# A change to a kernel

A Trainium2 kernel in raw Bass. Each change is traced through the code before it is run; then its result is given, and at the end why.

## The inputs

The reference program's inputs, by name, type and shape:

~~~text
x: float32 [64, 64, 256]
cond_8: float32 [64, 8]
L0_cond_W_base: float32 [256, 256]
L0_cond_b_base: float32 [256]
L0_cond_As: float32 [8, 16, 256]
L0_cond_Bs: float32 [8, 256, 16]
L0_ffn_gate_w: float32 [8, 256]
L0_ffn_w_gate: float32 [8, 256, 352]
L0_ffn_w_up: float32 [8, 256, 352]
L0_ffn_w_down: float32 [8, 352, 256]
L0_ffn_sw_gate: float32 [256, 704]
L0_ffn_sw_up: float32 [256, 704]
L0_ffn_sw_down: float32 [704, 256]
~~~

## The kernel

This version passes the check below. Parts that the changes do not touch are left out, as marked.

~~~python
from contextlib import ExitStack
import concourse.bass as bass
from concourse import mybir
F32 = mybir.dt.float32
F32R = mybir.dt.float32r
BF16 = mybir.dt.bfloat16
F16 = mybir.dt.float16
U16 = mybir.dt.uint16
I32 = mybir.dt.int32
ALU = mybir.AluOpType
ACT = mybir.ActivationFunctionType
AX = mybir.AxisListType
P = 128
TOPK = 2
LORA_SCALING = 2.0
ROUTED_SCALE = 2.5
def adaln_moe(nc, x, cond, w_base, b_base, lora_a, lora_b, gate_w, w_gate, w_up, w_down,
              sw_gate, sw_up, sw_down, out):
    NB, SEQ, D = x.shape
    E, RANK, _ = lora_a.shape
    F = w_gate.shape[2]
    FS = sw_gate.shape[1]
    T = NB * SEQ
    NT = T // P
# ... lines 25 to 27 left out
    FULL = F // P
    REST = F - FULL * P
    FC = FULL + 1
    NBLK = (TOPK * T + E * (P - 1)) // P
    NBLKP = NBLK + NBLK % 2
    GT = 512
    TG = GT // P
    NG = T // GT
# ... lines 36 to 38 left out
    NC = SFULL + 1
    SW = 2 * FS
    NPG = 5
    NPRE = NPG * NC
    UE = NPRE
    UP = NPRE + NBLK
    TURN = 12
    WARM = 14
# ... lines 47 to 60 stand in the diff
        def sem(name):
            return ctx.enter_context(nc.semaphore(name))
        bank = [ctx.enter_context(nc.psum_tensor(f"bank{i}", [P, 512], F32)) for i in range(8)]
        ident = sb("ident", [P, P])
# ... lines 65 to 70 stand in the diff
        with ExitStack() as own:
            sg_own = sb("sg_own", [P, K, SW], F32, own)
            sd_own = sb("sd_own", [P, NC, D], F32, own)
        sg_l = sb("sg_l", [P, K, SW], F32R)
        sd_l = sb("sd_l", [P, NC, D], F32R)
        xs_h = [sb("xs_h1", [P, K, GT], F32R)]
        with ExitStack() as own:
            xs_w = [sb("xs_w1", [P, K, GT], F32, own)]
        xs_l = [sb("xs_l1", [P, K, GT], F32R)]
        raw = sb("raw", [P, 2 * K, GT], U16)
        with ExitStack() as proj:
            xt_h = [sb(f"xt_h{i}", [P, K, GT], F32R, proj) for i in range(2)]
            xt_l = [sb(f"xt_l{i}", [P, K, GT], F32R, proj) for i in range(2)]
            x1_half = [sb(f"x1_half{i}", [P, TG, 2 * D], U16, proj) for i in range(2)]
        gt_h = [sb(f"gt_h{i}", [P, GT], F32R) for i in range(2)]
        gt_l = [sb(f"gt_l{i}", [P, GT], F32R) for i in range(2)]
# ... lines 87 to 102 stand in the diff
        with ExitStack() as own:
            rt_w = [sb(f"rt_w{i}", [P, D], F32, own) for i in range(2)]
        rt_l = [sb(f"rt_l{i}", [P, D], F32R) for i in range(2)]
        y_sb = sb("y_sb", [P, TG, D])
        GU, DN = K * 2 * F, FC * D
        REC = GU + DN
        HI, LO = 0, E * REC
        PAD = NT // 2
        R3 = [P, NT, E]
        def inside(what, at, shapes):
            with ExitStack() as own:
                sb(f"pad_{what}", [P, at], F32, own)
                return [sb(name, shape, dt, own) for name, shape, dt in shapes]
        w_own = inside("own", LO, [(f"w_own{e}", [P, REC], F32) for e in range(E)])
        xin0, xin1, x1_0, x1_1 = inside("a", HI + 4 * REC, [
            (f"{n}{i}", [P, TG, d], F32) for n, d in (("xin", D), ("x1_", DX)) for i in range(2)])
# ... lines 119 to 124 left out
        assert 2 * TG * (D + DX) + 32 <= 2 * REC
        assert 2 * GT + 2 * K * (ER + DX) + 3 * DX + NB + 96 <= 2 * REC
# ... lines 127 to 130 left out
        tri, ones, step128, upto, iota_pad, iota_blk, down_e, mark, upto0, upto1, pos = inside("d", LO + 6 * REC, [
            ("tri", [P, P], BF16), ("ones", [P, P], BF16), ("step128", [P, NT], F32), ("upto", [P, E, E], F32),
            ("iota_pad", [P, PADS], F32), ("iota_blk", [P, NBLKP], F32), ("down_e", [P, E], F32),
            ("mark", [P, PAD + NT + 1, E], BF16), ("upto_tile0", [P, PAD + NT, E], BF16),
            ("upto_tile1", [P, PAD + NT, E], BF16), ("pos", R3, F32)])
        upto_tile = [upto0, upto1]
        assert 2 * K * GT <= REC
        assert NT * E + 2 * P + NT + E * E + NBLKP + E + (PAD + NT + 1) * E * 3 // 2 + 112 <= REC
# ... lines 139 to 141 left out
        prob, prob2, tmp, hot0, hot1 = inside("f", HI + 7 * REC, [
            ("prob", R3, F32), ("prob2", R3, F32), ("tmp", R3, BF16), ("hot0", R3, BF16), ("hot1", R3, BF16)])
        hot = [hot0, hot1]
        red, ee, bend, bbase, tokens_to, pad_cmp, pads_f, slot_f, blk_cmp, blk_ef = inside("g", LO + 7 * REC, [
            ("red", [P, NT], F32), ("ee", [P, E, E], F32), ("bend", [P, E], F32), ("bbase", [P, E], F32),
            ("tokens_to", [P, E], F32), ("pad_cmp", [P, PADS, E], F32), ("pads_f", [P, PADS], F32),
            ("slot_f", [P, TOPK, NT], F32), ("blk_cmp", [1, NBLKP, E], BF16), ("blk_ef", [1, NBLKP], F32)])
        with ExitStack() as own:
            raw_p = sb("raw_p", [P, 2 * K, GT], U16, own)
            xs_h.append(sb("xs_h2", [P, K, GT], F32R, own))
            with ExitStack() as whole:
                xs_w.append(sb("xs_w2", [P, K, GT], F32, whole))
            xs_l.append(sb("xs_l2", [P, K, GT], F32R, own))
            acc = [sb(f"acc{j}", [P, TG, D], F32, own) for j in range(NG)]
            pick = [[sb(f"pick{c}_{j}", [P, TG, D], F32, own) for j in range(NG)] for c in range(TOPK)]
        assert K * GT * 3 + NG * 3 * TG * D <= 2 * E * REC
        w_all = sb("w_all", [P, 2, E, REC], F32R)
        s_ident, s_const = sem("s_ident"), sem("s_const")
        s_dg, s_da, s_dw, s_db, s_dc, s_dbias, s_dcond = (sem(f"s_d{n}") for n in ("g", "a", "w", "b", "c", "bias", "cond"))
        s_gT, s_aT, s_cT, s_fold = sem("s_gT"), sem("s_aT"), sem("s_cT"), sem("s_fold")
        s_cond, s_gate, s_ath, s_atl, s_wer = (sem(f"s_{n}") for n in ("cond", "gate", "ath", "atl", "wer"))
        s_wah, s_wal, s_bh, s_bl, s_bg = (sem(f"s_{n}") for n in ("wah", "wal", "bh", "bl", "bg"))
        s_xin = [sem(f"s_xin{i}") for i in range(2)]
        s_tx, s_txh, s_txl = sem("s_tx"), sem("s_txh"), sem("s_txl")
        s_H, s_hw, s_hwh, s_hwl = sem("s_H"), sem("s_hw"), sem("s_hwh"), sem("s_hwl")
        s_p, s_x1, s_half = sem("s_p"), sem("s_x1"), sem("s_half")
        s_x1st = [sem(f"s_x1st{i}") for i in range(2)]
        s_sraw = [sem(f"s_sraw{i}") for i in range(K + 1)]
        s_shi, s_slo = sem("s_shi"), sem("s_slo")
        s_wraw = [sem(f"s_wraw{n}") for n in range(E)]
        s_whi, s_wlo = sem("s_whi"), sem("s_wlo")
        s_pool = sem("s_pool")
        s_raw, s_word, s_xsh, s_xsl = sem("s_raw"), sem("s_word"), sem("s_xsh"), sem("s_xsl")
        s_G, s_U, s_act, s_g, s_gh, s_gl = (sem(f"s_{n}") for n in ("G", "U", "act", "mul", "gh", "gl"))
        s_D, s_first, s_fin = sem("s_D"), sem("s_first"), sem("s_fin")
        s_res, s_base = sem("s_res"), sem("s_base")
# ... lines 178 to 186 stand in the diff
        s_y = sem("s_y")
        s_sc = [sem(f"s_sc{i}") for i in range(4)]
        s_acc = [sem(f"s_acc{j}") for j in range(NG)]
        s_mix, s_emix, s_out = sem("s_mix"), sem("s_emix"), sem("s_out")
        block = ctx.enter_context(nc.Block())
        TX, MAIN, HB = bank[0:2], [bank[2], bank[3], bank[4], bank[6]], bank[5]
        G_B, U_B, Y_B = [bank[0], bank[2]], [bank[1], bank[3]], bank[4:6]
        RANK_B = bank[6]
        NB_AT = (NT + 1) * E
        PC_AT = NB_AT + E
        IOTA_AT = PC_AT + E
        assert IOTA_AT + NBLKP <= 512
# ... lines 199 to 203 left out
        def n_up(u):
            if u < NPRE:
# ... lines 206 to 223 left out
        def routed_part(e, i):
            lo, rows_of = ((0, P), (2 * F, P), (GU, P), (GU + FULL * D, REST))[i]
            hi = (2 * F, 4 * F, GU + FULL * D, REC)[i]
            return (w_own[e][0:rows_of, lo:hi], w_all[0:rows_of, 0, e, lo:hi], w_all[0:rows_of, 1, e, lo:hi])
# ... lines 228 to 236 stand in the diff
                if i >= 2:
                    sp.wait_ge(s_tx, 2 * (i - 1))
                sp.dma_start(xin[i % 2][:], x_rows[i * GT:(i + 1) * GT, :].rearrange("(t p) d -> p t d", p=P)
                             ).then_inc(s_xin[i % 2], 16)
# ... lines 241 to 251 left out
            def load_expert(e):
                for w, c in ((w_gate, 0), (w_up, F)):
                    sp.dma_start(w_own[e][:, 0:GU].rearrange("p (k f) -> p k f", k=K)[:, :, c:c + F],
# ... lines 255 to 258 left out
                sp.dma_start(dn[0:REST, FULL, :], w_down[e][FULL * P:F, :]).then_inc(s_wraw[e], 16)
            def store_x1(i):
                sp.wait_ge(s_half, 2 * (i + 1))
                sp.dma_start(x1_dram[i * GT:(i + 1) * GT, :].rearrange("(t p) d -> p t d", p=P), x1_half[i % 2][:]
                             ).then_inc(s_x1st[i % 2], 16)
            def load_raw(j, to):
                sp.wait_ge(s_x1st[j % 2], 16 * (j // 2 + 1))
# ... lines 266 to 277 stand in the diff
                sp.dma_start_transpose(turned[i % 4][:], slot_dram[i * P:(i + 1) * P, 0:2 * D]).then_inc(s_turn[i % 4], 16)
            load_x(0)
            sp.dma_start(base_raw[:], w_base.rearrange("(k p) c -> p k c", p=P)).then_inc(s_dw, 16)
            sp.dma_start(g_raw[:], gate_w).then_inc(s_dg, 16)
            sp.dma_start(b_row[:], b_base.rearrange("(k p) -> k p", p=P)).then_inc(s_dc, 16)
            sp.dma_start(bias[:, 0:D], b_base.rearrange("(a o) -> a o", a=1).broadcast_to([P, D])).then_inc(s_dbias, 16)
# ... lines 284 to 286 left out
            for i in range(NG):
                if i + 3 < NG:
# ... lines 289 to 295 left out
                if i == 3:
                    load_raw(0, raw)
                if i == NG - 1:
                    load_raw(1, raw)
                store_x1(i)
            def load_res(j):
                if j >= 1:
                    sp.wait_ge(s_base, 16 * j)
                sp.dma_start(y_sb[:], x_rows[j * GT:(j + 1) * GT, :].rearrange("(t p) d -> p t d", p=P)).then_inc(s_res, 16)
            def store_base(j):
                sp.wait_ge(s_fin, 2 * (j + 1))
                sp.dma_start(base_dram[j * GT:(j + 1) * GT, :].rearrange("(t p) d -> p t d", p=P), y_sb[:]).then_inc(s_base, 16)
            load_expert(2)
            sp.wait_ge(s_exp_in, NG)
# ... lines 310 to 346 stand in the diff
                sp.dma_start(acc[j][:], start[j * GT:(j + 1) * GT, :].rearrange("(t p) d -> p t d", p=P)).then_inc(s_acc[j], 16)
                for c in range(TOPK):
                    r = c * T + j * GT
                    sp.dma_start(pick[c][j][:], y_dram[r:r + GT, :].rearrange("(t p) d -> p t d", p=P)).then_inc(s_acc[j], 16)
# ... lines 351 to 356 left out
            def store_early(j):
                sp.wait_ge(s_emix, TOPK * TG * (j + 1))
# ... lines 359 to 361 left out
            load_raw(NPG + 1, raw_p)
            for i in range(4):
                sp.wait_ge(s_sc[i], 16 * ((NBLK - i + 3) // 4))
# ... lines 365 to 368 left out
            load_raw(NPG + 2, raw_p)
# ... lines 370 to 380 left out
            last = NG - 1
            for n, (first, end) in ((0, (0, 2)), (2, (3, 4))):
                sp.wait_ge(s_fin, 2 * last + n + 1)
                r = last * GT
                sp.dma_start(out_rows[r + first * P:r + end * P, :].rearrange("(t p) d -> p t d", p=P),
                             acc[last][:, first:end, :]).then_inc(s_out, 16)
            sp.wait_ge(s_out, 16 * (2 * (NG - NPG) + 1 + NPG))
        @block.gpsimd
        def _(pool):
            n_pool = [0]
            def link(ins):
                n_pool[0] += 1
                ins.then_inc(s_pool, 1)
                pool.wait_ge(s_pool, n_pool[0])
            def before_dma():
                pool.wait_ge(s_pool, n_pool[0])
                n_pool[0] += 1
                pool.tensor_tensor(spare[0:1, 1:2], spare[0:1, 0:1], spare[0:1, 0:1], ALU.add).then_inc(s_pool, 1)
            pool.memset(spare[:], 0.0)
            link(pool.memset(ident[:], 1.0))
            pool.affine_select(out=ident[:], in_=ident[:], compare_op=ALU.is_equal, fill=0.0, base=0,
                               pattern=[[-1, P]], channel_multiplier=1).then_inc(s_ident, 1)
            small = dict(allow_small_or_imprecise_dtypes=True)
# ... lines 404 to 409 stand in the diff
            link(pool.affine_select(out=tri[:], in_=tri[:], compare_op=ALU.is_gt, fill=0.0, base=0,
                                    pattern=[[1, P]], channel_multiplier=-1))
            link(pool.memset(upto[:], 1.0))
            link(pool.affine_select(out=upto[:], in_=upto[:], compare_op=ALU.is_ge, fill=0.0, base=0,
                                    pattern=[[1, E], [-1, E]], channel_multiplier=0))
# ... lines 415 to 417 left out
            pool.memset(mark[:, PAD + NT, :], 0.0).then_inc(s_const, 1)
# ... lines 419 to 423 left out
            def routed_low(e):
                for i in range(N_PART):
                    own_ap, hi, lo = routed_part(e, i)
                    pool.wait_ge(s_whi, TURN_OF[e] * N_PART + i + 1)
                    pool.tensor_tensor(lo, own_ap, hi.bitcast(F32), ALU.subtract).then_inc(s_wlo, 1)
            def split_low(j):
                b = xs_of(j)
                for k in range(K):
# ... lines 432 to 457 stand in the diff
            while d < NT:
                dst = upto_tile[step % 2]
                link(pool.tensor_tensor(dst[:, PAD:PAD + NT, :], src[:, PAD:PAD + NT, :],
                                        src[:, PAD - d:PAD + NT - d, :], ALU.add))
# ... lines 462 to 484 stand in the diff
                scatter(i)
            for j in range(NPG + 1, NG):
                split_low(j)
        @block.tensor
        def _(pe):
            def turn_x(i):
# ... lines 491 to 493 left out
                for k in range(K):
                    for t in range(TG):
# ... lines 496 to 507 left out
            def main(i, t):
                if i >= 1:
                    pe.wait_ge(s_x1, TG * (i - 1) + t + 1)
# ... lines 511 to 554 left out
            for o in range(K):
                mm = pe.matmul(bank[6][:, 4 * E:5 * E], gate_t[:, K * E + o:K * E + o + 1].broadcast_to([P, P]),
                               gate_t[:, o * E:(o + 1) * E], start=(o == 0), stop=(o == K - 1))
            mm.then_inc(s_fold, 1)
            for i in range(NG):
# ... lines 560 to 566 left out
                else:
                    for t in range(3):
                        main(i, t)
                    if i + 1 < NG:
# ... lines 571 to 582 left out
            def gate(j, c):
# ... lines 584 to 590 left out
                elif u == 1:
                    pe.wait_ge(s_x1, NT)
                elif u < NPRE or u > UP + 1:
# ... lines 594 to 598 left out
            def up(j, c):
                u = unit(j, c)
                if c < SFULL:
                    if 2 <= u < NPRE or u > UP + 1:
                        pe.wait_ge(s_gl, u - 1)
                    into(U_B[c % 2], j, SFULL + c, s_U)
            def down(j, c):
# ... lines 606 to 609 left out
                for t in range(TG):
                    if (j, c, t) == (NG - 1, NC - 1, 2):
# ... lines 612 to 623 left out
            def rank():
                pe.wait_ge(s_const, 1)
                pe.wait_ge(s_sums, 1)
                W = (NT + 1) * E
                sums = upto_tile[(NT.bit_length() - 2) % 2]
# ... lines 629 to 632 left out
            order = [(j, c) for j in range(NG) for c in range(NC)]
            for u, (j, c) in enumerate(order[:NPRE]):
# ... lines 635 to 640 left out
            down(*order[NPRE - 2])
            pe.wait_ge(s_wlo, N_PART * E)
            pe.wait_ge(s_blk, 1)
            def expert_of(b):
                _, es = nc.values_load_multi_w_load_instructions(
                    blk_e[0:1, bass.ds(b, 1)], engines=[mybir.EngineType.PE], min_val=0, max_val=E - 1,
# ... lines 647 to 654 left out
            def e_gate_up(i, par, e, following):
                pe.wait_ge(s_rtl, i + 1)
                e_next = e
                for to, c, ready in ((EG, 0, s_G), (EU, F, s_U)):
                    for k in range(K):
                        wh, wl = (w_all[:, h, bass.ds(e, 1), k * 2 * F + c:k * 2 * F + c + F]
                                  .rearrange("p e f -> p (e f)") for h in range(2))
                        mm = three_pass(pe, to[:, 0:F], rt_h[par][:, k * P:(k + 1) * P], rt_l[par][:, k * P:(k + 1) * P],
# ... lines 663 to 667 left out
            def e_down(i, par, e):
# ... lines 669 to 671 left out
                for c in range(FC):
                    n = P if c < FULL else REST
                    cols = slice(c * P, (c + 1) * P)
                    both = w_all[0:n, :, bass.ds(e, 1), GU + c * D:GU + (c + 1) * D].rearrange("p h e d -> p h (e d)")
                    high = w_all[0:n, 0, bass.ds(e, 1), GU + c * D:GU + (c + 1) * D].rearrange("p e d -> p (e d)")
# ... lines 677 to 688 left out
            down(*order[NPRE - 1])
            e_step(1, 1, before, expert, None)
            n_turns = (NBLK - 3) // TURN
# ... lines 692 to 699 left out
            for n in range(i, NBLK):
                before, expert = expert, e_step(n, n % 2, before, expert, None if n + 1 == NBLK else n + 1)
            e_turn_g(NBLK - 1)
            for v, (j, c) in enumerate(order[NPRE:]):
                gate(j, c)
                if v >= 2:
                    down(*order[NPRE + v - 2])
                if v == 0:
                    e_down(NBLK - 1, (NBLK - 1) % 2, before)
# ... lines 709 to 712 left out
        def _(sc):
# ... lines 714 to 726 left out
            def hw_high(i):
                sc.wait_ge(s_hw, i + 1)
                if i >= 1:
                    sc.wait_ge(s_p, TG * i)
# ... lines 731 to 740 left out
            def halves(i, h):
                sc.wait_ge(s_x1, TG * (i + 1))
                if i >= 2:
                    sc.wait_ge(s_x1st[i % 2], 16 * (i // 2))
                words = x1[i % 2][:].bitcast(U16).rearrange("p t (d h) -> p t d h", h=2)
                sc.copy(x1_half[i % 2][:, :, h * D:(h + 1) * D], words[:, :, 0:D, h]).then_inc(s_half, 1)
            def word(j, k, h):
# ... lines 748 to 751 left out
                words = xs_w[b][:, k, :].bitcast(U16).rearrange("p (t h) -> p t h", h=2)
                sc.copy(words[:, :, h], (raw if j <= NPG else raw_p)[:, 2 * h + k, :]).then_inc(s_word, 1)
# ... lines 754 to 774 left out
            def router_exp(i):
                sc.wait_ge(s_exp_in, i + 1)
                rows_of = slice(i * TG, (i + 1) * TG)
                sc.activation(prob[:, rows_of, :], pos[:, rows_of, :], ACT.Exp).then_inc(s_exp, 1)
            for i in range(NG):
# ... lines 780 to 785 left out
                if i + 1 < NG:
# ... lines 787 to 797 left out
            router_exp(NG - 1)
# ... lines 799 to 814 left out
            def r_word_high(i):
                sc.wait_ge(s_turn[i % 4], 16 * (i // 4 + 1))
                if i >= 2:
                    sc.wait_ge(s_U, n_up(UE + i - 2))
                words = rt_w[i % 2][:].bitcast(U16).rearrange("p (k s h) -> p k s h", k=K, h=2)
                sc.copy(words[:, :, :, 1], turned[i % 4][:, K:2 * K, :]).then_inc(s_rhi, 1)
            def r_high(i):
                sc.wait_ge(s_rlo, i + 1)
                sc.wait_ge(s_rhi, i + 1)
                sc.copy(rt_h[i % 2][:], rt_w[i % 2][:]).then_inc(s_rth, 1)
# ... lines 825 to 827 left out
            def e_silu(i):
                sc.wait_ge(s_G, UE + i + 1)
                sc.wait_ge(s_g, UE + i)
                sc.activation(act[:, 0:F], EG[:, 0:F], ACT.Silu).then_inc(s_act, 1)
            silu(0, 0)
            halves(NG - 1, 0)
            g_high(0, 0)
            halves(NG - 1, 1)
# ... lines 836 to 839 left out
            for u in range(1, NPRE):
                j, c = divmod(u, NC)
                silu(j, c)
                g_high(j, c)
                if c in (1, 2) and j + 1 < NPG:
                    split(j + 1, c - 1)
                if u in high_at:
# ... lines 847 to 858 stand in the diff
                e_high(i - 1)
                if i + 1 < NBLK:
                    r_high(i + 1)
                if 8 <= i < 14:
# ... lines 863 to 868 left out
            e_high(NBLK - 1)
            for u in range(UP, UP + (NG - NPG) * NC):
# ... lines 871 to 873 left out
                if c in (1, 2) and j + 1 < NG:
                    split(j + 1, c - 1)
            sc.wait_ge(s_fin, 2 * (NG - 1) + 2)
            sc.dma_start(out_rows[T - 2 * P:T - P, :], acc[NG - 1][:, 2, :]).then_inc(s_out, 16)
        @block.vector
        def _(v):
            v.wait_ge(s_dcond, 16)
            v.tensor_scalar(cond_er[:].rearrange("b (e r) -> b e r", e=E),
                            cond_in[:].rearrange("b (e r) -> b e r", r=1).broadcast_to([NB, E, RANK]),
                            LORA_SCALING, None, ALU.mult).then_inc(s_cond, 1)
# ... lines 884 to 890 left out
            def lora_weigh(i):
# ... lines 892 to 894 left out
                w = w_er[:, i * GB:(i + 1) * GB].rearrange("p (b o) -> p b o", o=1).broadcast_to([P, GB, SEQ])
                v.tensor_tensor(HB[:, 0:GT].rearrange("p (b o) -> p b o", b=GB),
                                HB[:, 0:GT].rearrange("p (b o) -> p b o", b=GB), w, ALU.mult).then_inc(s_hw, 1)
# ... lines 898 to 900 left out
            def add_bias(i, t):
                v.wait_ge(s_p, TG * i + t + 1)
# ... lines 903 to 908 left out
                v.tensor_tensor(x1[i % 2][:, t, :], MAIN[t][:, 0:DX], bias[:], ALU.add).then_inc(s_x1, 1)
# ... lines 910 to 916 left out
            def link(ins, cost=2):
                count[0] += 1
                ins.then_inc(s_r, 1)
                v.wait_ge(s_r, count[0])
                return cost
            def small(ins):
                return link(ins, cost=1)
            def logits_less_max(i):
                of, rows_of = x1[i % 2][:, :, D:DX], slice(i * TG, (i + 1) * TG)
                v.wait_ge(s_x1, TG * (i + 1))
                link(v.tensor_reduce(red[:, rows_of], of, AX.X, ALU.max))
                v.tensor_tensor(pos[:, rows_of, :], of, red[:, rows_of].rearrange("p (t o) -> p t o", o=1)
                                .broadcast_to([P, TG, E]), ALU.subtract).then_inc(s_exp_in, 1)
            for i in range(NG):
# ... lines 931 to 938 left out
                if i + 1 < NG:
                    x_low(i + 1, 0)
                add_bias(i, 1)
                if i + 1 < NG:
# ... lines 943 to 945 left out
            logits_less_max(NG - 1)
            def over_e(a):
                return a[:].rearrange("p (t o) -> p t o", o=1).broadcast_to([P, NT, E])
            def routing():
                v.wait_ge(s_const, 1)
                v.wait_ge(s_exp, NG)
                yield link(v.tensor_reduce(red[:], prob[:], AX.X, ALU.add))
                yield link(v.reciprocal(red[:], red[:]))
                yield link(v.tensor_tensor(prob[:], prob[:], over_e(red), ALU.mult))
                for c, p in enumerate((prob, prob2)):
                    yield link(v.tensor_reduce(top_v[c][:], p[:], AX.X, ALU.max))
                    yield link(v.tensor_tensor(tmp[:], p[:], over_e(top_v[c]), ALU.is_equal))
                    yield link(v.tensor_tensor(tmp[:], tmp[:], down_e[:].rearrange("p (o e) -> p o e", o=1)
                                               .broadcast_to([P, NT, E]), ALU.mult))
                    yield link(v.tensor_reduce(red[:], tmp[:], AX.X, ALU.max))
                    yield link(v.tensor_tensor(hot[c][:], tmp[:], over_e(red), ALU.is_equal))
                    if c == 0:
                        yield link(v.scalar_tensor_tensor(out=prob2[:].rearrange("p t e -> p (t e)"),
                                                          in0=hot[0][:].rearrange("p t e -> p (t e)"), scalar=-2.0,
                                                          in1=prob[:].rearrange("p t e -> p (t e)"),
                                                          op0=ALU.mult, op1=ALU.add), 3)
                v.tensor_tensor(mark[:, PAD:PAD + NT, :], hot[0][:], hot[1][:], ALU.add).then_inc(s_mark, 1)
                yield 1
            def weights():
                yield small(v.tensor_tensor(red_w[:], top_v[0][:], top_v[1][:], ALU.add))
                yield small(v.tensor_scalar(red_w[:], red_w[:], 1e-20, None, ALU.add))
                yield link(v.reciprocal(red_w[:], red_w[:]))
                for c in range(TOPK):
                    yield small(v.tensor_tensor(top_w[c][:], top_v[c][:], red_w[:], ALU.mult))
                    ins = v.tensor_scalar(top_w[c][:], top_w[c][:], ROUTED_SCALE, None, ALU.mult)
                    yield small(ins) if c == 0 else 1
                ins.then_inc(s_top_w, 1)
            def places():
                v.wait_ge(s_rank, 1)
                nb, ranks, n_of = RANK_B[:, NB_AT:NB_AT + E], RANK_B[:, 0:NT * E], RANK_B[:, NT * E:(NT + 1) * E]
                pads_to = RANK_B[:, PC_AT:PC_AT + E]
                over = tmp[:].rearrange("p t e -> p (t e)").rearrange("p (e t) -> p e t", e=E)
                yield link(v.tensor_tensor(over, RANK_B[:, NT * E:(NT + 1) * E].rearrange("p (e o) -> p e o", o=1)
                                           .broadcast_to([P, E, NT]),
                                           step128[:].rearrange("p (o t) -> p o t", o=1).broadcast_to([P, E, NT]),
                                           ALU.is_gt))
                yield link(v.tensor_reduce(nb, over, AX.X, ALU.add))
                yield small(v.tensor_tensor(ee[:], upto[:],
                                            nb.rearrange("p (o e) -> p o e", o=1).broadcast_to([P, E, E]), ALU.mult))
# ... lines 990 to 995 stand in the diff
                yield small(v.tensor_tensor(tokens_to[:], n_of, tokens_to[:], ALU.subtract))
                yield small(v.tensor_tensor(pads_to, tokens_to[:], bbase[:], ALU.add))
                yield small(v.tensor_tensor(pad_cmp[:],
                                            iota_pad[:].rearrange("p (b o) -> p b o", o=1).broadcast_to([P, PADS, E]),
                                            pads_to.rearrange("p (o e) -> p o e", o=1).broadcast_to([P, PADS, E]), ALU.is_ge))
                yield small(v.tensor_tensor(pad_cmp[:], n_of.rearrange("p (o e) -> p o e", o=1).broadcast_to([P, PADS, E]),
# ... lines 1002 to 1015 stand in the diff
                                           RANK_B[0:1, IOTA_AT:IOTA_AT + NBLKP].rearrange("p (b o) -> p b o", o=1)
                                           .broadcast_to([1, NBLKP, E]),
                                           bend[0:1, :].rearrange("p (o e) -> p o e", o=1).broadcast_to([1, NBLKP, E]),
                                           ALU.is_ge), 4)
                yield link(v.tensor_reduce(blk_ef[:], blk_cmp[:], AX.X, ALU.add), 4)
                v.tensor_scalar(blk_e[:], blk_ef[:], float(E - 1), None, ALU.min).then_inc(s_blk, 1)
                yield 1
# ... lines 1023 to 1025 left out
            def mul(j, c):
                u = unit(j, c)
                v.wait_ge(s_act, u + 1)
                if c < SFULL:
                    v.wait_ge(s_U, n_up(u))
                    v.tensor_tensor(U_B[c % 2][:, 0:GT], U_B[c % 2][:, 0:GT], act[:], ALU.mult).then_inc(s_g, 1)
                else:
                    v.tensor_tensor(G_B[c % 2][0:HALF, 0:GT], G_B[c % 2][HALF:P, 0:GT], act[HALF:P, :], ALU.mult
                                    ).then_inc(s_g, 1)
            def g_low(j, c):
# ... lines 1036 to 1039 left out
                elif j < NG - 1:
# ... lines 1041 to 1047 left out
            def final(j, to):
                for h in range(2):
# ... lines 1050 to 1053 left out
                    if j == NG - 1 and h == 1:
                        for t in range(2):
                            v.tensor_tensor(to[:, 2 + t, :], Y_B[1][:, t * D:(t + 1) * D], to[:, 2 + t, :], ALU.add
                                            ).then_inc(s_fin, 1)
                    else:
                        rows_of = to[:, 2 * h:2 * h + 2, :].rearrange("p t d -> p (t d)")
                        v.tensor_tensor(rows_of, Y_B[h][:, 0:2 * D], rows_of, ALU.add).then_inc(s_fin, 1)
            def base(j):
                v.wait_ge(s_res, 16 * (j + 1))
                final(j, y_sb)
            def r_word_low(i):
                v.wait_ge(s_turn[i % 4], 16 * (i // 4 + 1))
                if i >= 2:
                    v.wait_ge(s_U, n_up(UE + i - 2))
                words = rt_w[i % 2][:].bitcast(U16).rearrange("p (k s h) -> p k s h", k=K, h=2)
                v.tensor_copy(words[:, :, :, 0], turned[i % 4][:, 0:K, :]).then_inc(s_rlo, 1)
            def r_low(i):
                v.wait_ge(s_rth, i + 1)
                v.tensor_tensor(rt_l[i % 2][:], rt_w[i % 2][:], rt_h[i % 2][:].bitcast(F32), ALU.subtract
                                ).then_inc(s_rtl, 1)
# ... lines 1074 to 1077 left out
            def rows_low(j, k):
                b = xs_of(j)
                v.wait_ge(s_xsh, 2 * j + k + 1)
                v.tensor_tensor(xs_l[b][:, k, :], xs_w[b][:, k, :], xs_h[b][:, k, :].bitcast(F32), ALU.subtract
                                ).then_inc(s_xslv, 1)
# ... lines 1083 to 1089 stand in the diff
                mul(j, c)
                for steps, at in ((todo, steps_at), (place, places_at)):
                    some(steps, at.get(u, (0, 0))[0])
                g_low(j, c)
                if c == 0 and j >= 1:
                    base(j - 1)
                for steps, at in ((todo, steps_at), (place, places_at)):
                    some(steps, at.get(u, (0, 0))[1])
                if c in (2, 3) and j + 1 in BY_V:
                    rows_low(j + 1, c - 2)
                if u in low_at:
                    e, i = low_at[u]
                    weights_low(e, i)
# ... lines 1103 to 1111 stand in the diff
                if i >= 1:
                    v.wait_ge(s_gT_e, i)
                v.tensor_tensor(g[:, 0:F], EU[:, 0:F], act[:, 0:F], ALU.mult).then_inc(s_g, 1)
            def e_low(i):
                v.wait_ge(s_gh, UE + i + 1)
                v.tensor_tensor(gt_l[i % 2][:, 0:FC * P], TB[:, 0:FC * P], gt_h[i % 2][:, 0:FC * P].bitcast(F32),
                                ALU.subtract).then_inc(s_gl, 1)
            def e_y(i):
                v.wait_ge(s_D, UE + i + 1)
                if i < 4:
                    v.wait_ge(s_base, 16 * NPG)
# ... lines 1123 to 1128 stand in the diff
            base(NPG - 1)
            for i in range(1, NBLK):
                if i + 1 < NBLK:
                    r_word_low(i + 1)
                if i >= 2:
                    e_y(i - 2)
                e_low(i - 1)
# ... lines 1136 to 1141 stand in the diff
            def mix(j, to, picks, counted, before, some_of):
                for n in some_of:
                    c, t = divmod(n, TG)
                    if c == 1:
                        v.wait_ge(counted, before + t + 1)
                    v.scalar_tensor_tensor(out=to[:, t, :], in0=picks[c][:, t, :], scalar=top_w[c][:, j * TG + t:j * TG + t + 1],
                                           in1=to[:, t, :], op0=ALU.mult, op1=ALU.add).then_inc(counted, 1)
            def sums(j, first, end):
                v.wait_ge(s_acc[j], 16 * (1 + TOPK))
                counted, before = (s_emix, TOPK * TG * j) if j < NPG else (s_mix, TOPK * TG * (j - NPG))
                mix(j, acc[j], [pick[c][j] for c in range(TOPK)], counted, before, range(first, end))
# ... lines 1153 to 1158 left out
            for n in range((NG - NPG) * NC):
                j, c = NPG + n // NC, n % NC
                mul(j, c)
                if (j, c) in one_at:
                    of, first = one_at[(j, c)]
                    sums(of, first, first + 1)
                g_low(j, c)
                if c == 0 and j > NPG:
                    v.wait_ge(s_mix, TOPK * TG * (j - NPG))
# ... lines 1168 to 1170 left out
            v.wait_ge(s_mix, TOPK * TG * (NG - NPG))
            final(NG - 1, acc[NG - 1])
_INS = ['x', 'cond_8', 'L0_cond_W_base', 'L0_cond_b_base', 'L0_cond_As', 'L0_cond_Bs', 'L0_ffn_gate_w',
        'L0_ffn_w_gate', 'L0_ffn_w_up', 'L0_ffn_w_down', 'L0_ffn_sw_gate', 'L0_ffn_sw_up', 'L0_ffn_sw_down']
def kernel(**inputs):
# ... lines 1176 to 1181 left out
    for name in _INS:
        a = _np.ascontiguousarray(inputs[name])
        arrays[f"in_{name}_dram"] = a
        args.append(nc.dram_tensor(f"in_{name}_dram", a.shape, _mybir.dt.from_np(a.dtype), kind="ExternalInput").ap())
    args.append(nc.dram_tensor("out_0_dram", inputs['x'].shape, _mybir.dt.float32, kind="ExternalOutput").ap())
# ... lines 1187 to 1189 left out
~~~

## The check

Each version is built for the chip and then run in the instruction-level simulator with its race detector on. The run must end, and the outputs must be finite and agree with the reference within bounds. A version can fail by a data race, a semaphore race, a deadlock, NaN or inf, wrong values, a read of memory that it has not written, or a refusal by the build. The simulator fills memory that was never written with NaN and refuses most reads of bytes that still belong to an earlier tile. The race detector takes semaphore waits and drains, with what follows from them, as order. Queue order serves between TensorE's matmuls and transposes, except in the row-tile case below; on another engine it does not order a compute instruction's write after an earlier compute instruction's read, whatever the distance. It also counts as data races, when nothing orders them, two engines on one PSUM bank and 32-partition quadrant, reads included; two matmuls from different row tiles of one tiling mode into one bank and quadrant; and two Pool instructions in which different Q7 cores both read or both write the same 16 partitions, the cores being counted from each operand's start partition. A wait on an engine's compute instruction covers its earlier compute instructions. Most reads of SBUF or PSUM bytes last written under another tensor's name are refused, padding included.

## Change 1, to the kernel above

~~~diff
--- before.py
+++ after.py
@@ -47,14 +47,13 @@
     RANK_AT = 5
     PADS = NBLK - TOPK * T // P
     ROW = 2 * D + 16
-    N_STAGE = 4
     assert K == 2 and ER == P and E == 8 and HALF == 64 and GT % SEQ == 0 and NG == 8 and NC == 6
     x_rows = x.rearrange("b s d -> (b s) d")
     out_rows = out.rearrange("b s d -> (b s) d")
     x1_dram = nc.dram_tensor("x1_halves", (T, 2 * D), U16, kind="Internal").ap()
     base_dram = nc.dram_tensor("base_rows", (NPG * GT, D), F32, kind="Internal").ap()
     slot_dram = nc.dram_tensor("slot_rows", (NBLK * P, ROW), U16, kind="Internal").ap()
-    y_dram = nc.dram_tensor("y_rows", (TOPK * T + PADS * P, D), F32, kind="Internal").ap()
+    y_dram = nc.dram_tensor("y_rows", (TOPK * T + P, D), F32, kind="Internal").ap()
     with ExitStack() as ctx:
         def sb(name, shape, dt=F32, where=ctx):
             return where.enter_context(nc.sbuf_tensor(name, shape, dt))
@@ -65,6 +64,8 @@
         spare = sb("spare", [1, 4])
         top_w = [sb(f"top_w{c}", [P, NT]) for c in range(TOPK)]
         dst_i = sb("dst_i", [P, NBLK], I32)
+        came = sb("came", [P, NBLK, 2], U16)
+        pad_i = sb("pad_i", [P, PADS], I32)
         blk_e = sb("blk_e", [1, NBLKP], I32)
         sg_h = sb("sg_h", [P, K, SW], F32R)
         sd_h = sb("sd_h", [P, NC, D], F32R)
@@ -87,16 +88,16 @@
         with ExitStack() as own:
             sb("act_of_block", [P, F], F32, own)
             g = sb("g", [P, F], F32, own)
+            empty = sb("empty", [P, ROW], U16, own)
+            assert F * 4 + ROW <= 4 * GT
         act = sb("act", [P, GT])
         with ExitStack() as own:
-            ids = sb("ids", [P, TOPK, NT], I32, own)
-            pad_ids = sb("pad_ids", [P, PADS], I32, own)
+            marks = sb("marks", [P, NT, 2], U16, own)
             slot_i = sb("slot_i", [P, TOPK, NT], I32, own)
-            pad_i = sb("pad_i", [P, PADS], I32, own)
             top_v = [sb(f"top_v{c}", [P, NT], F32, own) for c in range(TOPK)]
             red_w = sb("red_w", [P, NT], F32, own)
-            stage = [sb(f"stage{i}", [P, TOPK, ROW], U16, own) for i in range(N_STAGE)]
-        assert NT * 7 + PADS * 2 + N_STAGE * ROW <= GT + 8 * D
+            stage = [sb(f"stage{i}", [P, TG, ROW], U16, own) for i in range(2)]
+        assert NT * 6 + TG * ROW <= GT + 8 * D
         sb("act_end", [P, GT])
         turned = [sb(f"turned{i}", [P, 2 * K, P], U16) for i in range(4)]
         rt_h = [sb(f"rt_h{i}", [P, D], F32R) for i in range(2)]
@@ -178,9 +179,10 @@
         s_r, s_exp, s_exp_in = sem("s_r"), sem("s_exp"), sem("s_exp_in")
         s_mark, s_sums, s_rank = sem("s_mark"), sem("s_sums"), sem("s_rank")
         s_pad_i, s_slot_i, s_blk, s_top_w = sem("s_pad_i"), sem("s_slot_i"), sem("s_blk"), sem("s_top_w")
-        s_stage = [sem(f"s_stage{i}") for i in range(N_STAGE)]
-        s_put = [sem(f"s_put{i}") for i in range(N_STAGE)]
-        s_dst = sem("s_dst")
+        s_stage = [sem(f"s_stage{i}") for i in range(2)]
+        s_put = [sem(f"s_put{i}") for i in range(4)]
+        s_pad = [sem(f"s_pad{i}") for i in range(PADS)]
+        s_came, s_dst, s_ids = sem("s_came"), sem("s_dst"), sem("s_ids")
         s_turn = [sem(f"s_turn{i}") for i in range(4)]
         s_xslv = sem("s_xslv")
         s_rlo, s_rhi, s_rth, s_rtl, s_gT_e = sem("s_rlo"), sem("s_rhi"), sem("s_rth"), sem("s_rtl"), sem("s_gT_e")
@@ -228,9 +230,9 @@
         N_PART = 4
         BY_V = (2, 3, 4)
         TURN_OF = [0, 1, 2, 3, 4, 5, 7, 6]
-        def pads_in(b):
-            return len(range(b, PADS, N_STAGE))
-        STORE_AT = (6, 9, 18, 28)
+        def all_put(n):
+            return s_put[n % 4], 16 * TOPK * TG * (n // 4 + 1)
+        STORE_AT = (2, 5, 7)
         @block.sync
         def _(sp):
             def load_x(i):
@@ -266,12 +268,15 @@
                 if 1 <= j <= NPG or j >= NPG + 2:
                     sp.wait_ge(s_xsh, 2 * j)
                 sp.dma_start_transpose(to[:], x1_dram[j * GT:(j + 1) * GT, :]).then_inc(s_raw, 16)
-            def load_stage(t):
-                b = t % N_STAGE
-                sp.wait_ge(s_put[b], 16 * (pads_in(b) + TOPK * (t // N_STAGE)))
-                sp.dma_start(stage[b][:, :, 0:2 * D], x1_dram[t * P:(t + 1) * P, :].rearrange("(o p) d -> p o d", o=1)
-                             .broadcast_to([P, TOPK, 2 * D])).then_inc(s_stage[b], 16)
+            def load_stage(n):
+                b = n % 2
+                if n >= 2:
+                    sp.wait_ge(*all_put(n - 2))
+                sp.dma_start(stage[b][:, :, 0:2 * D], x1_dram[n * GT:(n + 1) * GT, :].rearrange("(t p) d -> p t d", p=P)
+                             ).then_inc(s_stage[b], 16)
             def turn_rows(i):
+                if i < PADS:
+                    sp.wait_ge(s_pad[i], 16)
                 if i >= 4:
                     sp.wait_ge(s_rlo, i - 3)
                     sp.wait_ge(s_rhi, i - 3)
@@ -310,37 +315,33 @@
             for i in range(2):
                 sp.wait_ge(s_x1st[i], 16 * (NG // 2))
             load_res(0)
+            load_stage(0)
+            load_stage(1)
             load_expert(3)
             load_raw(2, raw)
             load_expert(4)
             load_expert(5)
             store_base(0)
             load_res(1)
-            for t in range(4):
-                load_stage(t)
             sp.wait_ge(s_blk, 1)
             load_expert(7)
             load_expert(6)
-            for t in range(4, NT):
-                if t in STORE_AT:
-                    j = STORE_AT.index(t)
-                    if j >= 1:
-                        store_base(j)
-                        load_res(j + 1)
+            load_raw(3, raw)
+            for n in range(2, NG):
+                load_stage(n)
+                if n in STORE_AT:
+                    j = STORE_AT.index(n) + 1
+                    store_base(j)
+                    load_res(j + 1)
                     if j + 3 <= NPG:
                         load_raw(j + 3, raw)
-                load_stage(t)
-            for b in range(N_STAGE):
-                sp.wait_ge(s_put[b], 16 * (pads_in(b) + TOPK * (NT // N_STAGE)))
+            for n in range(NG - 4, NG):
+                sp.wait_ge(*all_put(n))
             sp.wait_ge(s_top_w, 1)
             for i in range(4):
                 turn_rows(i)
-            sp.dma_start(dst_i[:].bitcast(U16).rearrange("p (b h) -> p b h", h=2),
-                         slot_dram[:, 2 * D:2 * D + 2].rearrange("(b p) h -> p b h", p=P)).then_inc(s_dst, 16)
-            for i in range(4, 6):
-                turn_rows(i)
             store_base(NPG - 1)
-            for i in range(6, NBLK):
+            for i in range(4, NBLK):
                 turn_rows(i)
             def load_sums(j):
                 start = base_dram if j < NPG else x_rows
@@ -404,6 +405,7 @@
             pool.iota(down_e[:], pattern=[[-1, E]], base=E, channel_multiplier=0, **small)
             pool.iota(step128[:], pattern=[[P, NT]], base=0, channel_multiplier=0, **small)
             pool.iota(iota_pad[:], pattern=[[P, PADS]], base=0, channel_multiplier=1, **small)
+            pool.iota(dst_i[:], pattern=[[P, NBLK]], base=0, channel_multiplier=1)
             pool.iota(iota_blk[:], pattern=[[1, NBLKP]], base=0, channel_multiplier=0, **small)
             pool.memset(ones[:], 1.0)
             link(pool.memset(tri[:], 1.0))
@@ -432,26 +434,15 @@
                     pool.wait_ge(s_xsh, 2 * j + k + 1)
                     pool.tensor_tensor(xs_l[b][:, k, :], xs_w[b][:, k, :], xs_h[b][:, k, :].bitcast(F32),
                                        ALU.subtract).then_inc(s_xsl, 1)
-            def number(b):
-                return stage[b][:, :, 2 * D:2 * D + 2].bitcast(I32)
-            def put(b, c, where):
-                pool.indirect_dma_start(slot_dram, bass.IndirectOffsetOnAxis(ap=where, axis=0),
-                                        stage[b][:, c, :], None).then_inc(s_put[b], 16)
+            def into_slots(rows, where, done):
+                pool.indirect_dma_start(slot_dram, bass.IndirectOffsetOnAxis(ap=where, axis=0), rows, None).then_inc(done, 16)
             for i in range(N_SPART):
                 shared_low(i)
             split_low(0)
             routed_low(0)
             pool.wait_ge(s_x1, NT)
-            pool.iota(ids[:], pattern=[[T, TOPK], [P, NT]], base=0, channel_multiplier=1)
-            link(pool.iota(pad_ids[:], pattern=[[P, PADS]], base=TOPK * T, channel_multiplier=1))
-            for i in range(2):
-                pool.wait_ge(s_x1st[i], 16 * (NG // 2))
-            for b in range(N_STAGE):
-                ins = pool.memset(stage[b][:], 0)
-            link(ins)
-            for n in range(PADS):
-                b, c = n % N_STAGE, n // N_STAGE
-                link(pool.tensor_copy(number(b)[:, c, :], pad_ids[:, n:n + 1]))
+            link(pool.iota(slot_i[:, 0, :], pattern=[[P, NT]], base=0, channel_multiplier=1))
+            pool.tensor_copy(marks[:, :, 0], slot_i[:, 0, :]).then_inc(s_ids, 1)
             split_low(1)
             pool.wait_ge(s_mark, 1)
             src, d, step = mark, 1, 0
@@ -462,23 +453,35 @@
                 src, d, step = dst, 2 * d, step + 1
             assert d == 2 * PAD and src is upto_tile[(step - 1) % 2]
             pool.tensor_copy(spare[0:1, 3:4], spare[0:1, 0:1]).then_inc(s_sums, 1)
-            routed_low(1)
+            for i in range(2):
+                pool.wait_ge(s_x1st[i], 16 * (NG // 2))
+            for b in range(2):
+                ins = pool.memset(stage[b][:, :, 2 * D + 2:ROW], 0)
+            link(ins)
+            pool.wait_ge(s_slot_i, 1)
+            for n in range(NG):
+                b = n % 2
+                pool.wait_ge(s_stage[b], 16 * (n // 2 + 1))
+                link(pool.tensor_copy(stage[b][:, :, 2 * D:2 * D + 2], marks[:, n * TG:(n + 1) * TG, :]))
+                for r in range(TG):
+                    t = n * TG + r
+                    for c in range(TOPK):
+                        into_slots(stage[b][:, r, :], slot_i[:, c, t:t + 1], s_put[n % 4])
+                    if (n, r) == (NG - 1, 1):
+                        pool.wait_ge(*all_put(n - 1))
+                        pool.wait_ge(s_top_w, 1)
+                        link(pool.memset(empty[:].bitcast(F32), 0.0))
+                        link(pool.iota(empty[:, 2 * D:2 * D + 2].bitcast(I32), pattern=[[0, 1]], base=T - 2 ** 16,
+                                       channel_multiplier=1))
             pool.wait_ge(s_pad_i, 1)
             for n in range(PADS):
-                put(n % N_STAGE, n // N_STAGE, pad_i[:, n:n + 1])
-            pool.wait_ge(s_slot_i, 1)
-            for t in range(NT):
-                b = t % N_STAGE
-                pool.wait_ge(s_stage[b], 16 * (t // N_STAGE + 1))
-                link(pool.tensor_copy(number(b), ids[:, :, t:t + 1]))
-                for c in range(TOPK):
-                    put(b, c, slot_i[:, c, t:t + 1])
+                into_slots(empty[:], pad_i[:, n:n + 1], s_pad[n])
+            pool.wait_ge(s_dst, 1)
             def scatter(i):
                 pool.wait_ge(s_y, i + 1)
                 before_dma()
                 pool.indirect_dma_start(y_dram, bass.IndirectOffsetOnAxis(ap=dst_i[:, i:i + 1], axis=0),
                                         y_sb[:, i % 4, :], None).then_inc(s_sc[i % 4], 16)
-            pool.wait_ge(s_dst, 16)
             for i in range(NBLK):
                 if i == 14:
                     split_low(NPG)
@@ -847,12 +850,16 @@
                     e, i = high_at[u]
                     routed_high(e, i)
                     routed_high(e, i + 1)
-                if u == NPRE - 2:
-                    r_word_high(0)
-                    r_high(0)
+            r_word_high(0)
+            r_high(0)
             r_word_high(1)
             e_silu(0)
             r_high(1)
+            for n in range(NG - 4, NG):
+                sc.wait_ge(*all_put(n))
+            for n in range(PADS):
+                sc.wait_ge(s_pad[n], 16)
+            sc.dma_start(came[:], slot_dram[:, 2 * D:2 * D + 2].rearrange("(b p) n -> p b n", p=P)).then_inc(s_came, 16)
             for i in range(1, NBLK):
                 if i + 1 < NBLK:
                     r_word_high(i + 1)
@@ -990,6 +997,16 @@
                 yield small(v.tensor_reduce(bend[:], ee[:], AX.X, ALU.add))
                 yield small(v.tensor_tensor(bbase[:], bend[:], nb, ALU.subtract))
                 yield small(v.tensor_scalar(bbase[:], bbase[:], float(P), None, ALU.mult))
+                yield link(v.tensor_tensor(ranks.rearrange("p (t e) -> p t e", e=E), ranks.rearrange("p (t e) -> p t e", e=E),
+                                           bbase[:].rearrange("p (o e) -> p o e", o=1).broadcast_to([P, NT, E]),
+                                           ALU.add))
+                for c in range(TOPK):
+                    yield link(v.tensor_tensor(prob[:], ranks.rearrange("p (t e) -> p t e", e=E), hot[c][:], ALU.mult))
+                    yield link(v.tensor_reduce(slot_f[:, c, :], prob[:], AX.X, ALU.add))
+                v.wait_ge(s_ids, 1)
+                v.tensor_copy(marks[:, :, 1], slot_f[:, 0, :])
+                v.tensor_copy(slot_i[:], slot_f[:]).then_inc(s_slot_i, 1)
+                yield 1
                 yield small(v.tensor_tensor(ee[:], upto[:],
                                             n_of.rearrange("p (o e) -> p o e", o=1).broadcast_to([P, E, E]), ALU.mult))
                 yield small(v.tensor_reduce(tokens_to[:], ee[:], AX.X, ALU.add))
@@ -1002,14 +1019,6 @@
                                             pad_cmp[:], ALU.mult))
                 yield small(v.tensor_reduce(pads_f[:], pad_cmp[:], AX.X, ALU.add))
                 v.tensor_tensor(pad_i[:], pads_f[:], iota_pad[:], ALU.add).then_inc(s_pad_i, 1)
-                yield 1
-                yield link(v.tensor_tensor(ranks.rearrange("p (t e) -> p t e", e=E), ranks.rearrange("p (t e) -> p t e", e=E),
-                                           bbase[:].rearrange("p (o e) -> p o e", o=1).broadcast_to([P, NT, E]),
-                                           ALU.add))
-                for c in range(TOPK):
-                    yield link(v.tensor_tensor(prob[:], ranks.rearrange("p (t e) -> p t e", e=E), hot[c][:], ALU.mult))
-                    yield link(v.tensor_reduce(slot_f[:, c, :], prob[:], AX.X, ALU.add))
-                v.tensor_copy(slot_i[:], slot_f[:]).then_inc(s_slot_i, 1)
                 yield 1
                 yield small(v.tensor_copy(RANK_B[:, IOTA_AT:IOTA_AT + NBLKP], iota_blk[:]))
                 yield link(v.tensor_tensor(blk_cmp[:],
@@ -1083,7 +1092,7 @@
             todo, place, weigh = routing(), places(), weights()
             steps_at = {0: (0, 8), 1: (3, 6), 2: (3, 6), 3: (1, 0)}
             places_at = {4: (0, 4), 5: (3, 6), 6: (3, 6), 7: (3, 8), 8: (3, 1000)}
-            low_at = {10: (2, 0), 11: (2, 2), 13: (3, 0), 14: (3, 2), 16: (4, 0), 17: (4, 2), 19: (5, 0), 20: (5, 2),
+            low_at = {9: (1, 0), 10: (1, 2), 11: (2, 2), 13: (2, 0), 14: (3, 2), 15: (3, 0), 16: (4, 0), 17: (4, 2), 19: (5, 0), 20: (5, 2),
                       22: (7, 0), 23: (7, 2), 26: (6, 0), 27: (6, 2)}
             for u in range(NPRE):
                 j, c = divmod(u, NC)
@@ -1103,9 +1112,6 @@
                     weights_low(e, i + 1)
                 if u == NPRE - 5:
                     some(weigh, 1000)
-                if u == NPRE - 2:
-                    r_word_low(0)
-                    r_low(0)
             def e_mul(i):
                 v.wait_ge(s_act, UE + i + 1)
                 v.wait_ge(s_U, n_up(UE + i))
@@ -1123,6 +1129,13 @@
                 else:
                     v.wait_ge(s_sc[i % 4], 16 * (i // 4))
                 v.tensor_reduce(y_sb[:, i % 4, :], YE[i % 2][:, 0:2 * D].rearrange("p (h d) -> p d h", h=2), AX.X, ALU.add).then_inc(s_y, 1)
+            def destinations():
+                v.wait_ge(s_came, 16)
+                link(v.tensor_tensor(dst_i[:], came[:, :, 1], dst_i[:], ALU.not_equal))
+                v.scalar_tensor_tensor(out=dst_i[:], in0=dst_i[:], scalar=float(T), in1=came[:, :, 0],
+                                       op0=ALU.mult, op1=ALU.add).then_inc(s_dst, 1)
+            r_word_low(0)
+            r_low(0)
             r_word_low(1)
             e_mul(0)
             r_low(1)
@@ -1136,6 +1149,8 @@
                 if i + 1 < NBLK:
                     r_low(i + 1)
                 e_mul(i)
+                if i == 2:
+                    destinations()
             e_y(NBLK - 2)
             e_low(NBLK - 1)
             e_y(NBLK - 1)
~~~

### Trace

1. Hunks, in order.
- `N_STAGE` goes; `y_dram` shrinks to `TOPK*T + P` rows.
- New persistent `came` (U16) and `pad_i`.
- New `empty`, placed after `g` inside the span of `act`.
- `marks` replaces `ids`/`pad_ids`; `stage` becomes 2 buffers of `[P, TG, ROW]`.
- Semaphores: 2 `s_stage`, 4 `s_put`, `s_pad[PADS]`, `s_came`, `s_ids`.
- `all_put(n)` and `STORE_AT = (2, 5, 7)`.
- `load_stage` loads a whole group; `turn_rows` waits on `s_pad[i]`.
- The SP order changes and the `dst_i` DMA goes.
- Pool gains an iota into `dst_i` and fills `marks`; it loses `routed_low(1)`; the put loop and the pad scatters are rewritten, and the `empty` fill is new.
- ScalarE moves `r_word_high(0)` later and issues the `came` DMA.
- VectorE computes slots earlier, writes `marks[:,:,1]`, takes expert 1 in `low_at`, and adds `destinations()`.

2. Sizes. NG=8 and GT=512 give T=4096, NT=32, TG=4. K=2 gives D=256. NBLK=(8192+1016)//128=71, PADS=71-64=7, ROW=528 elements (1056 B).

3. Layout of the `marks` scope. The scope is freed, so later tensors overlay it.
- `marks` is bytes 0-128, `slot_i` 128-384, `top_v` 384-640, `red_w` 640-768.
- `stage0` is 768-4992, `stage1` 4992-9216.
- The assert gives 192+2112=2304 <= 512+2048 words, so it holds.
- Overlays: `act_end` 0-2048, `turned` 4×1024 at 2048-6144, `rt_h` 6144-8192, `rt_w`/`rt_l` 8192-10240.
- Persistent growth is `came` 284 B plus `pad_i` 28 B. The SBUF total cannot be formed from the printed lines.

4. Put loop counts. Each n issues TG×TOPK=8 scatters, adding 128 to `s_put[n%4]`. `all_put(0)`=128 and `all_put(4)`=256 on `s_put0`; `all_put(7)`=256 on `s_put3`.
- Can the wait for 128 on `s_put0` be met by puts of n=4? Those need `s_stage0`>=48, which comes from `load_stage(4)`. That load is issued after `load_stage(2)` waited on `all_put(0)`, so the count is unambiguous.
- The number copy for n=2 overwrites bytes that the puts of n=0 read. It follows `s_stage0`>=32, and that DMA was issued after `all_put(0)`. Closed.
- `load_stage(0)` and `load_stage(1)` follow the `s_x1st` waits and write columns 0:512. The Pool memset writes 514:528 and the number copy 512:514, all disjoint.

5. Do `turned` writes clash with `stage`? SP waits `all_put(4..7)` and `s_top_w` before `turn_rows(0)`, and `r_word_high(0)` follows `s_turn`. The transpose of block i reads `slot_dram` rows, yet of the `s_pad` semaphores it waits itself only on `s_pad[i]`, for i < PADS. A pad n can land in a block other than n. With iota_pad plus a nonnegative offset, pad slot indices for pad n lie at or beyond row 128n. Block i rows are below 128(i+1), and `pad_i = pads_f + iota_pad` >= 128n. So only n<=i can land there, and the in-order SP waits cover them.

6. Where does `empty` lie? The scope holds `act_of_block` (F×4 bytes), then `g` (F×4 bytes), then `empty` (1056 B). The assert is `F*4 + ROW <= 4*GT`, i.e. 4F+528 <= 2048.
- `act` is `[P, GT]` F32, 2048 B, starting where `act_of_block` starts. The real end of `empty` is 8F+1056.
- The assert counts in half-size units against 4096 B, which is `act` plus `act_end`: 8F+1056 <= 4096.
- F is bounded by the earlier asserts. `2*TG*(D+DX)+32 <= 2*REC` with DX=264 gives REC >= 2096. `e_down` uses FULL, REST and a hi of `4*F`; `gt` holds FC×P <= 512.
- The passing code writes `g` while `act[:,0:F]` is live. The Pool waits `all_put(6)` and `s_top_w` before filling `empty`, which indicates it lies beyond `act`, over the `marks` scope. That needs 8F >= 2048, i.e. F >= 256; the assert needs F <= 380.

7. What does `empty` overlay for F in 257..380? It starts at offset 8F-2048 of the `marks` scope and ends by 2048, within `act_end`.
- At (n=7, r=1) the puts of r=2,3 still read `slot_i[:, c, 30:32]`, at bytes 248-256 and 376-384. In-flight puts of r=0,1 also read their offsets there.
- For F >= 304, `empty` starts at byte 384 or later and clears `slot_i`. It then covers at most `top_v`, `red_w` and `stage0`.
- `stage0` was last read by the puts of n=6, covered by `all_put(6)`. Earlier puts of n=4 are covered through `s_stage0`>=64.
- `top_v` and `red_w` are covered by `s_top_w`.
- Here the overlap with `slot_i` is not shown.
- `g` spans up to 8F and is first written by `e_mul(0)`, after the turns, disjoint from `empty`.

8. `slot_i` write after read. The Pool copy reads `slot_i[:,0,:]` and increments `s_ids`; VectorE waits on `s_ids` before writing `slot_i`. `marks[:,:,1]` is written ahead of the `s_slot_i` increment, which covers earlier instructions. Slots stay below 9088 and fit U16. The two copies read `slot_f` after its `link`.

9. Expert 1 low parts. `routed_low(1)` is removed from Pool and `weights_low(1, 0..3)` runs at u=9,10. The number of low parts is still 32. `weights_low` is left out, including which semaphore it increments and its `s_whi` wait. Pool's `routed_low(0)` stays early. The order (2,2) before (2,0) and (3,2) before (3,0) shifts against `high_at`, which is not printed. At u=11, (2,2) runs where it ran before; (3,2) keeps u=14; the others move later. No new early wait arises.

10. `destinations()`. `dst_i` holds the iota 128b+p, written before `s_const`, which VectorE waited on in `routing`.
- A choice-0 row has mark equal to its slot and gets dst = token. A choice-1 row gets T+token.
- For pads, the I32 value T-65536+p has low half T+p and high half 0xFFFF. So dst = 2T+p, below 2T+P.
- Pads in different blocks share rows 2T+p. `scatter(i)` and `scatter(i+1)` use different `s_sc`; they are ordered only four apart, through `e_y`'s wait.
- Pad rows fill the tail of each expert's last block, and the trailing unused blocks hold only pads. With 64 blocks of tokens plus at most about 8 partial ones in 71, several trailing blocks are typically all pads, about three for average tails.
- Consecutive all-pad blocks, and the last expert's tail beside them, each write `y_dram` rows 8192..8319 with no wait between them. The Trainium skill, "DMA: Bandwidth & Descriptors", states that the same queue does not order two DMAs; only the completion semaphore does. The earlier version gave each pad its own row through `pad_ids`.

11. Deadlock check. The `came` DMA needs the pads, which need only `s_pad_i` and `s_top_w`. `destinations` at i=2 precedes `e_y(4)`'s `s_sc` wait, and `e_y(0)` increments `s_y` independently. No cycle appears.

12. Weighing. The staging and overlay accesses close on printed waits. The unordered write-after-write of neighbouring scatters onto the shared dump rows of `y_dram` follows from step 10 whenever two blocks within four of each other hold pads on the same partition. The outputs never read those rows, so values would be right, but the detector should report the overlap. Forecast: a data race in DRAM.

Verdict before the run: it fails with a data race (chance of passing: 30 in 100).

### Result

The version failed with a data race.

~~~text
RaceCondition: Single-core race (core 0)
WRITE(y_rows) without proper synchronization with prior op WRITE(y_rows) that updates s_sc2 to 272, but this WRITE only waited on s_sc2 >= 256. Both are SDMA packets (numbered per (queue, engine) ring, over the whole run, in the order their producers registered them): prior is packet #137 on SWDGE queue 0 (qPoolDynamic) engine 10; current is packet #138 on SWDGE queue 0 (qPoolDynamic) engine 10: same ring (engine 10), but no packet from #137 up to (not including) #138 carries DMB or WB, and a bit on the later packet itself orders nothing before it. Remedy: DMB or WB on the earlier packet (or o [cut]
Prior Instruction I-1183 :  PL DMACopy out=[dt.float32@y_rows_set:[[256, 8320], [1, 256]]] in=[dt.float32@y_sb_set+512:[[1024, 128], [1, 256]], dt.int32@dst_i_set+66:[[71, 128], [1, 1]], R[Pool_last_index_1181]] queue=qPoolDynamic mode=Copy oob_is_err=True cce_op=AluOpType.bypass single_packet=False ant_dge_precooked=False  update:S[s_sc2]+=16
Current Instruction I-1189 :  PL DMACopy out=[dt.float32@y_rows_set:[[256, 8320], [1, 256]]] in=[dt.float32@y_sb_set+768:[[1024, 128], [1, 256]], dt.int32@dst_i_set+67:[[71, 128], [1, 1]], R[Pool_last_index_1187]] queue=qPoolDynamic mode=Copy oob_is_err=True cce_op=AluOpType.bypass single_packet=False ant_dge_precooked=False  update:S[s_sc3]+=16
~~~

## Trying a fix

Step 10 found this. The packets are scatters 66 and 67: current waited on `s_sc2` >= 256, prior raises it to 272; the remedy text is cut. Pads need distinct rows of `y_rows`: numbering `empty` anew per scatter supplies them without slowing every `scatter`.

~~~diff
--- before.py
+++ after.py
@@ -54,5 +54,5 @@
     base_dram = nc.dram_tensor("base_rows", (NPG * GT, D), F32, kind="Internal").ap()
     slot_dram = nc.dram_tensor("slot_rows", (NBLK * P, ROW), U16, kind="Internal").ap()
-    y_dram = nc.dram_tensor("y_rows", (TOPK * T + P, D), F32, kind="Internal").ap()
+    y_dram = nc.dram_tensor("y_rows", (TOPK * T + PADS * P, D), F32, kind="Internal").ap()
     with ExitStack() as ctx:
         def sb(name, shape, dt=F32, where=ctx):
@@ -476,4 +476,8 @@
             pool.wait_ge(s_pad_i, 1)
             for n in range(PADS):
+                if n >= 1:
+                    pool.wait_ge(s_pad[n - 1], 16)
+                    link(pool.iota(empty[:, 2 * D:2 * D + 2].bitcast(I32), pattern=[[0, 1]], base=T - 2 ** 16 + n * P,
+                                   channel_multiplier=1))
                 into_slots(empty[:], pad_i[:, n:n + 1], s_pad[n])
             pool.wait_ge(s_dst, 1)
~~~

Pad n on partition p now goes to row 8192 + 128n + p, at most 9087 of 9088, so no two scatters share a row. The high half stays 0xFFFF. Waiting for `s_pad[n - 1]` frees `empty` before its number changes, and `link` orders the next read. The new waits need only DMA completions and Pool's own iotas, so no cycle appears. A second fault behind the first, in the last scatters or the sums, remains possible. Chance of passing: 86 in 100.

The patched version passed the check.

The run confirms that distinct pad rows end the race; the patched version was not run on a chip. The patch cures the fault. It gives up the smaller `y_dram` and the overlap of the pad scatters, each of which after the first now waits for `s_pad[n - 1]`. By the code, a wait in each `scatter` for the one before it would also do (not run), but would order all 71 blocks. That the try avoids "slowing every `scatter`" was not timed.

## Why change 1 failed

The Trainium skill, "DMA: Bandwidth & Descriptors", states that a later DMA on the same engine and queue may complete before an earlier one has finished writing, and that a wait on the earlier one's completion semaphore orders them. Before the change `scatter` had the same waits, and the separate row that `pad_ids` gave each pad kept its writes apart. By the code only the checker objects: the printed `pick` loads read rows below 2T and never the shared rows (not run on a chip).

The trace in hindsight. The forecast of a data race was right, and step 10 decided it with the real cause.

Step 11 is false in "need only `s_pad_i` and `s_top_w`": the pad scatters also follow Pool's waits on `s_x1st`, `s_slot_i`, `s_stage` and `all_put(6)`. Step 12's "on the same partition" holds for the partition of `empty`, which sets row 2T+p; the block's partition is shifted by `pads_f`. Its "within four" is one too many, since `e_y`'s wait orders blocks exactly four apart. In step 10 a partly filled tail block writes only as many of the rows 8192..8319 as it holds pads. In step 6 the `4*F` bound stands in `routed_part`, not in `e_down`.

Steps 6 and 7 left F open, though the printed input shapes give it as 352; step 9 rested on `weights_low` and `high_at`, and step 10's "about three" was a guess. Step 7's "the overlap with `slot_i` is not shown" is false: step 6's REC >= 2096, with REC = 4F + FC×D and F <= 380 (so FC <= 3), gives F >= 332, above the 304 that clears `slot_i`. Step 1's "inside the span of `act`" is false for the same reason: `empty` starts at 8F >= 2656 bytes, past the 2048 bytes of `act`.

The message confirms D=256, NBLK=71 and 8320 rows. The patched version keeps the `empty` overlay and `low_at`, which settles those doubts in the simulator.

To carry over. When a change alters how an indirect scatter's destination indices are formed, work out the row that each entry gets, padding included. Check that no two scatters without a completion wait between them can name the same row. The checker reports this even for a row that nothing reads, where the values do not depend on it.
